# A change to a kernel

A Trainium2 kernel in Tile for eight cores. Each change is traced through the code before it is run; then its result is given, and at the end why.

## The inputs

From the reference program:

~~~python
kernel_name = 'mk_seq_preln_d1_jaxref_r8_e4fd31'
_drawn_inputs = setup_float32
def setup_float32(seed: int=0):
    np.random.seed(seed)
    _w = jnp.asarray
    def _L0_attn_setup():
        import jax, jax.numpy as jnp
        import numpy as np
        HIDDEN = 256
        NUM_HEADS = 16
        HEAD_DIM = 128
        WINDOW = 128
        ROPE_THETA = 10000.0
        B, L = (1, 512)
        def _apply_rotary(x, cos, sin):
            d2 = x.shape[-1] // 2
            x1, x2 = (x[..., :d2], x[..., d2:])
            return jnp.concatenate([x1 * cos - x2 * sin, x2 * cos + x1 * sin], axis=-1)
        key = jax.random.key(0)
        k0, k1, k2, k3, k4 = jax.random.split(key, 5)
        s = 1.0 / np.sqrt(HIDDEN)
        return {'hidden_states': jax.random.normal(k0, (B, L, HIDDEN), dtype=jnp.float32), 'wq': jax.random.normal(k1, (HIDDEN, NUM_HEADS * HEAD_DIM), dtype=jnp.float32) * s, 'wk': jax.random.normal(k2, (HIDDEN, NUM_HEADS * HEAD_DIM), dtype=jnp.float32) * s, 'wv': jax.random.normal(k3, (HIDDEN, NUM_HEADS * HEAD_DIM), dtype=jnp.float32) * s, 'wo': jax.random.normal(k4, (NUM_HEADS * HEAD_DIM, HIDDEN), dtype=jnp.float32) * s}
    _L0_attn_in = _L0_attn_setup()
    def _L0_ffn_setup():
        import jax, jax.numpy as jnp
        import numpy as np
        EPS = 1e-08
        def _bit_quant(w):
            scale = jnp.maximum(jnp.mean(jnp.abs(w)), EPS)
            w_ternary = jnp.clip(jnp.round(w / scale), -1.0, 1.0)
            return w + jax.lax.stop_gradient(w_ternary - w)
        key = jax.random.key(0)
        k = jax.random.split(key, 5)
        emb, dff = (256, 1024)
        B, S = (4, 256)
        x = jax.random.normal(k[0], (B, S, emb), dtype=jnp.float32)
        w1 = jax.random.normal(k[1], (dff, emb), dtype=jnp.float32) * 0.02
        b1 = jax.random.normal(k[2], (dff,), dtype=jnp.float32) * 0.02
        w2 = jax.random.normal(k[3], (emb, dff), dtype=jnp.float32) * 0.02
        b2 = jax.random.normal(k[4], (emb,), dtype=jnp.float32) * 0.02
        return {'x': x, 'w1': w1, 'b1': b1, 'w2': w2, 'b2': b2}
    _L0_ffn_in = _L0_ffn_setup()
    _d = {'L0_attn_hidden_states': _L0_attn_in['hidden_states'], 'L0_attn_wq': _L0_attn_in['wq'], 'L0_attn_wk': _L0_attn_in['wk'], 'L0_attn_wv': _L0_attn_in['wv'], 'L0_attn_wo': _L0_attn_in['wo'], 'L0_ffn_w1': _L0_ffn_in['w1'], 'L0_ffn_b1': _L0_ffn_in['b1'], 'L0_ffn_w2': _L0_ffn_in['w2'], 'L0_ffn_b2': _L0_ffn_in['b2']}
    _x0 = _d['L0_attn_hidden_states']
    _d['L0_attn_hidden_states'] = jax.random.normal(jax.random.fold_in(jax.random.key(0), 1), (1, 1024, 256), dtype=_x0.dtype)
    del _x0
    return _d
def setup_float32(seed=0):
    import zlib
    import numpy as np
    out = dict(_drawn_inputs(seed))
    spreads = {}
    factors = {'L0_ffn_b1': 42.62, 'L0_ffn_b2': 64.0}
    for name, (base, spread) in spreads.items():
        noise = np.random.default_rng([zlib.crc32(name.encode()), seed]).standard_normal(out[name].shape)
        drawn = base * np.exp(spread * noise) if base else spread * noise
        out[name] = jnp.asarray(drawn.astype(out[name].dtype))
    for name, factor in factors.items():
        out[name] = (out[name] * factor).astype(out[name].dtype)
    return out
def setup_inputs():
    return {k: jnp.asarray(v).astype(jnp.bfloat16) for k, v in setup_float32(0).items()}
~~~

## The kernel

This version passes the check below.

~~~python
import numpy as np
import ml_dtypes
import concourse.bass as bass
from concourse import mybir
from concourse.libnrt import (
    PhysicalAddress,
    get_dma_mask_from_physical,
    logical_to_physical_core_id,
)
BF = mybir.dt.bfloat16
F32 = mybir.dt.float32
ALU = mybir.AluOpType
ACT = mybir.ActivationFunctionType
AX = mybir.AxisListType
ET = mybir.EngineType
EPS = 1e-5
NEG = -1e30
SCALE = 128 ** -0.5
ALL = ("core_a", "core_b", "hbm")
def input_shard_spec():
    return {
        "L0_attn_hidden_states": (None, ("core_a", "core_b"), None),
        "L0_attn_wq": (None, "hbm"),
        "L0_attn_wk": (None, "hbm"),
        "L0_attn_wv": (None, "hbm"),
        "L0_attn_wo": ("hbm", None),
        "L0_ffn_w1": (ALL, None),
        "L0_ffn_w2": (None, ALL),
    }
def _tables():
    inv = 1.0 / 10000.0 ** (np.arange(0, 128, 2, dtype=np.float64) / 128)
    f = inv[:, None, None] * np.arange(1024, dtype=np.float64).reshape(4, 256)
    t = np.stack([np.cos(f), np.sin(f), -np.sin(f)], axis=2)
    return np.concatenate([t, t], axis=0).astype(ml_dtypes.bfloat16)
def _masks():
    q = np.arange(128)[:, None]
    k = np.arange(128)[None, :]
    prev = np.where(k > q, 0.0, NEG)
    diag = np.where(k <= q, 0.0, NEG)
    return np.concatenate([prev, diag, np.full((128, 128), NEG), diag], axis=1).astype(ml_dtypes.bfloat16)
def _sel():
    return np.repeat(np.eye(8), 128, axis=1).astype(ml_dtypes.bfloat16)
def kernel(tc, ins, outs):
    nc = tc.nc
    x = ins["L0_attn_hidden_states"]
    wq, wk, wv, wo = (ins["L0_attn_" + n] for n in ("wq", "wk", "wv", "wo"))
    w1, b1, w2, b2 = (ins["L0_ffn_" + n] for n in ("w1", "b1", "w2", "b2"))
    out = outs[0]
    cs_d = nc.inline_tensor(_tables(), "rope_table")
    mk_d = nc.inline_tensor(_masks(), "mask_table")
    id_d = nc.inline_tensor(np.eye(128, dtype=ml_dtypes.bfloat16), "ident_table")
    se_d = nc.inline_tensor(_sel(), "sel_table")
    from contextlib import ExitStack
    with ExitStack() as es:
        cp = es.enter_context(tc.tile_pool(name="const", bufs=1))
        wp = es.enter_context(tc.tile_pool(name="work", bufs=3))
        sp = es.enter_context(tc.tile_pool(name="small", bufs=8))
        pp = es.enter_context(tc.tile_pool(name="psum", bufs=1, space=bass.MemoryType.PSUM))
        def ps_tile(name, shape=(128, 512), dt=F32, tag="mm", bufs=3):
            return pp.tile(list(shape), dt, name=name, tag=tag, bufs=bufs)
        es.enter_context(tc.manual_schedule(engines={ET.PE, ET.Activation, ET.DVE, ET.Pool, ET.SP}))
        xt = cp.tile([128, 2, 256], BF, name="xt")
        nc.sync.dma_start(out=xt[:], in_=x.rearrange("b (t p) d -> p (b t) d", p=128))
        wf_sb = cp.tile([128, 2, 256], BF, name="wf_sb")
        nc.scalar.dma_start(out=wf_sb[:, 0, :], in_=w1[:, :])
        nc.scalar.dma_start(
            out=wf_sb[:, 1, :].rearrange("p (t f) -> p t f", t=2), in_=w2.rearrange("(t p) f -> p t f", p=128)
        )
        ident = cp.tile([128, 128], BF, name="ident")
        nc.sync.dma_start(out=ident[:], in_=id_d[:])
        cs = cp.tile([128, 3, 256], BF, name="cs")
        mask1 = cp.tile([128, 256], BF, name="mask1")
        wq_sb = cp.tile([128, 2, 2, 512], BF, name="wq_sb")
        wk_sb = cp.tile([128, 2, 2, 512], BF, name="wk_sb")
        wv_sb = cp.tile([128, 2, 2, 512], BF, name="wv_sb")
        def load_w(dst, src, n):
            nc.sync.dma_start(
                out=dst[:, n], in_=src.rearrange("(k p) n -> p k n", p=128)[:, :, n * 512:(n + 1) * 512]
            )
        load_w(wk_sb, wk, 0)
        load_w(wq_sb, wq, 0)
        mask0 = cp.tile([128, 256], BF, name="mask0")
        for arm in tc.SwitchCoreId([ET.SP], n=512):
            rank = arm.logical % 8
            nc.sync.dma_start(out=cs[:], in_=cs_d[:, rank // 2])
            nc.sync.dma_start(out=mask0[:], in_=mk_d[:, 256:512] if rank < 2 else mk_d[:, 0:256])
        nc.sync.dma_start(out=mask1[:], in_=mk_d[:, 0:256])
        load_w(wv_sb, wv, 0)
        load_w(wq_sb, wq, 1)
        load_w(wk_sb, wk, 1)
        wo_sb = cp.tile([128, 8, 256], BF, name="wo_sb")
        b1_sb = cp.tile([8, 128], BF, name="b1_sb")
        nc.sync.dma_start(out=b1_sb[:], in_=b1.rearrange("(t p) -> t p", p=128))
        b2_sb = cp.tile([1, 256], BF, name="b2_sb")
        nc.sync.dma_start(out=b2_sb[:], in_=b2.rearrange("(o d) -> o d", o=1))
        sel = cp.tile([8, 1024], BF, name="sel")
        nc.sync.dma_start(out=sel[:], in_=se_d[:])
        def late_load(i):
            if i == 0:
                nc.gpsimd.memset(wv_sb[0:1, 1, 0, 0:2], 0.0)
                load_w(wv_sb, wv, 1)
            else:
                nc.gpsimd.memset(wo_sb[0:1, 4 * i - 4, 0:2], 0.0)
                for h in range(4 * i - 4, 4 * i, 2 // i):
                    hs = slice(h, h + 2 // i)
                    nc.sync.dma_start(out=wo_sb[:, hs], in_=wo.rearrange("(h p) d -> p h d", p=128)[:, hs])
        wsum = cp.tile([128, 2], F32, name="wsum")
        wsplit = cp.tile([128, 3, 2], BF, name="wsplit")
        wsum_r = cp.tile([128, 8, 6], BF, name="wsum_r")
        fsend = cp.tile([128, 512], BF, name="fsend")
        fT = cp.tile([128, 8, 512], BF, name="fT")
        ysend = cp.tile([128, 256], BF, name="ysend")
        yown = cp.tile([128, 256], BF, name="yown")
        yrecv = cp.tile([128, 256], BF, name="yrecv")
        zsend = cp.tile([128, 256], BF, name="zsend")
        kh = [cp.tile([128, 2, 128], BF, name="kh%d" % p) for p in range(4)]
        vh = [cp.tile([128, 512], BF, name="vh%d" % n) for n in range(2)]
        gath = [cp.tile([128, 4, 256], BF, name="gath%d" % t) for t in range(2)]
        flag = cp.tile([128, 4], F32, name="flag")
        dum = cp.tile([128, 512], BF, name="dum")
        epsc = cp.tile([128, 1], F32, name="epsc")
        nc.vector.memset(epsc[:], EPS)
        nc.vector.memset(dum[:], 0.0)
        ones = cp.tile([128, 128], BF, name="ones")
        nc.vector.memset(ones[:], 1.0)
        one1 = cp.tile([1, 128], BF, name="one1")
        nc.vector.memset(one1[:], 1.0)
        cc = es.enter_context(
            tc.collective(
                replica_groups=[list(range(8))],
                shared_outs=[wsum_r[:], fT[:], yrecv[:]] + [t[:] for t in gath + kh + vh],
                sems=14,
            )
        )
        s_w, s_f, s_y, s_z0, s_z1, s_z2, *s_h = cc.sems
        s_k, s_v, s_done, s_zdone = s_h[:4], s_h[4:6], s_h[6], s_h[7]
        def route(arm, r):
            me = int(arm) % 128
            rank = arm.logical % 8
            dst = logical_to_physical_core_id(arm.logical - rank + r, arm.node_id_4)
            pa = PhysicalAddress.from_phys(dst, node_id=arm.node_id_4)
            return dict(pid=pa.pnc, routing_id=pa.rid, dma_engine_mask=get_dma_mask_from_physical(me, dst))
        def warm(n, src, tag, w=512):
            wps = ps_tile("wps", tag=tag, bufs=1)
            for _ in range(n):
                nc.tensor.matmul(wps[:, 0:w], dum[:, 0:128], src[:, 0:w], start=True, stop=True)
        nc.scalar.preload_act_table_set("abs_reciprocal_sqrt_and_small")
        parity = nc.scalar.partition_id() % 2
        warm(8, dum[:], "s0")
        junk = cp.tile([128, 256], BF, name="junk")
        def w_abs(i):
            nc.scalar.activation(out=junk[:], in_=wf_sb[:, i, :], func=ACT.Abs, accum_out=wsum[:, i:i + 1])
        rest = cp.tile([128, 2], F32, name="rest")
        def send_sums():
            for t in range(3):
                cur = wsum if t == 0 else rest
                nc.gpsimd.tensor_copy(out=wsplit[:, t, :], in_=cur[:])
                if t < 2:
                    nc.gpsimd.tensor_tensor(out=rest[:], in0=cur[:], in1=wsplit[:, t, :], op=ALU.subtract)
            cc.remote_dma_broadcast_einops(
                wsum_r[:], wsplit[:].rearrange("p a b -> p (a b)"), remote_sem=s_w, local_sem=s_done,
                repeat="R p f -> S p R f",
            )
        def stats(src, n):
            st = sp.tile([128, n, 6], F32, name="bnst")
            mv = cp.tile([128, n, 2], F32, name="bnmv%d" % n)
            for t in range(n):
                nc.vector.bn_stats(out=st[:, t, :], in_=src[:, t, :])
            for t in range(n):
                nc.vector.bn_aggr(out=mv[:, t, :], in_=st[:, t, :])
            return mv
        def rstd_ln(mv, n):
            rs = cp.tile([128, n], F32, name="rstd%d" % n)
            for t in range(n):
                nc.scalar.activation(
                    out=rs[:, t:t + 1], in_=mv[:, t, 1:2], func=ACT.Abs_reciprocal_sqrt, bias=epsc[:]
                )
            return rs
        def normalize(dst, src, mv, rs, t):
            nc.vector.tensor_scalar(
                out=dst, in0=src, scalar1=mv[:, t, 0:1], scalar2=rs[:, t:t + 1], op0=ALU.subtract, op1=ALU.mult
            )
        for arm in tc.SwitchCoreId([ET.Pool], n=512):
            rank = arm.logical % 8
            nc.gpsimd.memset(flag[:, 1:2], 1.0 - rank % 2)
            nc.gpsimd.memset(flag[:, 2:3], 1.0 * (rank % 2))
        for t in range(2):
            nc.gpsimd.memset(gath[t][:].rearrange("p a b -> p (a b)").bitcast(F32), 0.0)
        def to_next(dst, src, sem):
            for arm in tc.SwitchCoreId([ET.Pool], n=512):
                to = route(arm, (arm.logical % 8 + 2) % 8)
                if to["dma_engine_mask"].bit_count() == 16:
                    to["dma_engine_mask"] = 0xFF00 if arm.logical % 2 else 0x00FF
                assert to["dma_engine_mask"].bit_count() == 8
                cc.remote_dma(dst, src, remote_sem=sem, local_sem=s_done, **to)
        dsel = cp.tile([128, 2, 128], BF, name="dsel")
        xn = cp.tile([128, 2, 256], BF, name="xn")
        xnT = cp.tile([128, 2, 256], BF, name="xnT")
        def x_tr(t, tag="mm", bufs=3):
            ps = ps_tile("tp", (128, 2, 128), BF, tag=tag, bufs=bufs)
            for k in range(2):
                nc.tensor.transpose(ps[:, k, :], xn[:, t, k * 128:(k + 1) * 128], ident[:])
            return ps
        def x_ev(t, ps, on_act=False):
            (nc.scalar.copy if on_act else nc.vector.tensor_copy)(out=xnT[:, :, t * 128:(t + 1) * 128], in_=ps[:])
        mv = stats(xt[:], 2)
        rs = rstd_ln(mv, 2)
        w_abs(0)
        for t in range(2):
            nc.vector.tensor_scalar(
                out=dsel[:, t, :], in0=ident[:], scalar1=flag[:, 1 + t:2 + t], scalar2=None, op0=ALU.mult
            )
        for t in range(2):
            normalize(xn[:, t, :], xt[:, t, :], mv, rs, t)
        nident = cp.tile([128, 128], BF, name="nident")
        nc.vector.tensor_scalar(out=nident[:], in0=ident[:], scalar1=-1.0, scalar2=None, op0=ALU.mult)
        tp1 = x_tr(0)
        tp2 = x_tr(1)
        w_abs(1)
        x_ev(0, tp1, on_act=True)
        send_sums()
        x_ev(1, tp2)
        v_sb = cp.tile([128, 2, 1024], BF, name="v_sb")
        oT = cp.tile([128, 8, 256], BF, name="oT")
        y_ps = ps_tile("y_ps", (128, 2, 256), tag="y", bufs=1)
        yflat = y_ps[:].rearrange("p a b -> p (a b)")
        V = {}
        def v_mm(n, t, dst=None):
            ps = ps_tile("vps")[:] if dst is None else dst
            V[n, t] = ps
            for k in range(2):
                nc.tensor.matmul(
                    ps, xnT[:, k, t * 128:(t + 1) * 128], wv_sb[:, n, k], start=(k == 0), stop=(k == 1)
                )
        def v_ev(n, t):
            nc.scalar.copy(out=v_sb[:, t, n * 512:(n + 1) * 512], in_=V[n, t])
        def v_at(p, hh, blk):
            h = 2 * p + hh
            if blk < 0:
                return vh[h // 4][:, h % 4 * 128:h % 4 * 128 + 128]
            return v_sb[:, blk, h * 128:h * 128 + 128]
        QK, PQ, PK = {}, {}, {}
        def proj(dst, w, hp, ab):
            for k in range(2):
                for hh in range(2):
                    c = ((hp % 2) * 2 + hh) * 128 + ab * 64
                    nc.tensor.matmul(
                        dst[hh * 64:hh * 64 + 64], w[:, hp // 2, k, c:c + 64], xnT[:, k, :], start=(k == 0), stop=(k == 1)
                    )
        def q_mm(hp):
            QK[hp] = wp.tile([128, 2, 512], BF, name="qk")
            PQ[hp] = ps_tile("psq", (128, 2, 256))
            for ab in range(2):
                proj(PQ[hp][:, ab, :], wq_sb, hp, ab)
        def q_ev(hp):
            nc.scalar.copy(out=QK[hp][:, :, 256:512], in_=PQ[hp][:])
        def own(w, off, tag, bufs):
            ps = []
            for ab in range(2):
                ps.append(ps_tile("ps0", (128, 256), tag=tag if bufs > 1 else tag % ab, bufs=bufs))
                proj(ps[ab][:], w, 0, ab)
            for ab in range(2):
                (nc.vector.tensor_copy if ab == 0 and off == 0 else nc.scalar.copy)(out=QK[0][:, ab, off:off + 256], in_=ps[ab][:])
        def k_mm(hp):
            PK[hp] = ps_tile("psk", (128, 2, 256))
            for ab in range(2):
                proj(PK[hp][:, ab, :], wk_sb, hp, ab)
        def k_ev(hp):
            nc.scalar.copy(out=QK[hp][:, :, 0:256], in_=PK[hp][:])
        T1, T2, QR = {}, {}, {}
        def rope_t1(hp, e, lo=0, hi=512):
            if hp not in T1:
                T1[hp] = wp.tile([128, 2, 512], BF, name="t1", bufs=2)
            g = (hi - lo) // 256
            tab = cs[:, 0, :].unsqueeze(1).unsqueeze(1).broadcast_to([128, 2, g, 256])
            o, i = (t[:, :, lo:hi].rearrange("p a (g n) -> p a g n", g=g) for t in (T1[hp], QK[hp]))
            e.tensor_tensor(out=o, in0=i, in1=tab, op=ALU.mult)
        def rope_t2(hp, e, abs_=(1, 0), lo=0, hi=512):
            if hp not in T2:
                T2[hp] = wp.tile([128, 2, 512], BF, name="t2", bufs=2)
            g = (hi - lo) // 256
            for ab in abs_:
                o, i = (t.rearrange("p (g n) -> p g n", g=g) for t in (T2[hp][:, ab, lo:hi], QK[hp][:, 1 - ab, lo:hi]))
                tab = cs[:, 2 - ab, :].unsqueeze(1).broadcast_to([128, g, 256])
                e.tensor_tensor(out=o, in0=i, in1=tab, op=ALU.mult)
        def rope_add(hp, lo=0, hi=512):
            if hp not in QR:
                QR[hp] = wp.tile([128, 4, 2, 128], BF, name="qr", bufs=4)
            g = (hi - lo) // 128
            t1, t2 = (t[hp][:, :, lo:hi].rearrange("p a (g n) -> p a g n", g=g) for t in (T1, T2))
            nc.vector.tensor_tensor(
                out=QR[hp][:, lo // 128:hi // 128].rearrange("p g a n -> p a g n"), in0=t1, in1=t2, op=ALU.add
            )
        def k_send(hp):
            to_next(kh[hp][:], QR[hp][:, 1], s_k[hp])
        def k_recv(hp):
            cc.wait_inc(s_k[hp], 8, acquire=[kh[hp][:]])
        def v_send(n):
            to_next(vh[n][:], v_sb[:, 1, n * 512:(n + 1) * 512], s_v[n])
        def v_recv(n):
            cc.wait_inc(s_v[n], 8, acquire=[vh[n][:]])
        S, ST, SM, NM, P, PN = {}, {}, {}, {}, {}, {}
        def s_mm(hp, js=(1, 0), tag="s"):
            qr = QR[hp]
            if tag == "h" or 1 in js:
                ST[hp] = [ps_tile("s_ps%d" % hh, (128, 2, 256), tag="%s%d" % (tag, hh), bufs=1) for hh in range(2)]
            st = ST[hp]
            for j in js:
                S[hp, j] = [st[hh][:, j, :] for hh in range(2)]
                if j == 1:
                    parts = [(0, 256, qr[:, 0:2])]
                else:
                    parts = [(128, 256, qr[:, 0:1]), (0, 128, kh[hp][:].unsqueeze(1))]
                one_by_one = j == 0 and tag == "s"
                for who in ((0,), (1,)) if one_by_one else ((0, 1),):
                    for lo, hi, keys in parts:
                        if lo == 0 and j == 0 and who[0] == 0:
                            k_recv(hp)
                        for ab in range(2):
                            for hh in who:
                                b = hh * 64
                                nc.tensor.matmul(
                                    S[hp, j][hh][:, lo:hi], qr[b:b + 64, 2 + j, ab, :], keys[b:b + 64, :, ab, :],
                                    start=(ab == 0), stop=(ab == 1),
                                )
        def row_max(u):
            p, j = u
            for hh in range(2):
                if j == 0 or p == 0:
                    sm = S[u][hh]
                else:
                    sm = wp.tile([128, 256], F32, name="sm", bufs=6)[:]
                nm = sp.tile([128, 1], F32, name="nm")
                nc.vector.tensor_tensor_reduce(
                    out=sm, in0=S[u][hh], in1=(mask0 if j == 0 else mask1)[:], scale=-SCALE, scalar=3e38,
                    op0=ALU.add, op1=ALU.min, accum_out=nm[:],
                )
                SM[u, hh], NM[u, hh] = sm, nm
        def exp(u):
            P[u] = wp.tile([128, 2, 256], BF, name="p", bufs=4), sp.tile([128, 2], F32, name="l")
            p, l = P[u]
            for hh in range(2):
                nc.scalar.activation(
                    out=p[:, hh, :], in_=SM[u, hh], func=ACT.Exp, bias=NM[u, hh][:], scale=-1.0,
                    accum_out=l[:, hh:hh + 1],
                )
        RL = {}
        def recip(u):
            RL[u] = sp.tile([128, 2], F32, name="rl")
            nc.vector.reciprocal(out=RL[u][:], in_=P[u][1][:])
        def scale(u, hhs=(0, 1)):
            if u not in PN:
                PN[u] = wp.tile([128, 2, 256], BF, name="pn", bufs=4)
            for hh in hhs:
                nc.vector.tensor_scalar(
                    out=PN[u][:, hh, :], in0=P[u][0][:, hh, :], scalar1=RL[u][:, hh:hh + 1], scalar2=None, op0=ALU.mult
                )
        def scale_pool(u):
            PN[u] = wp.tile([128, 2, 256], BF, name="pn", bufs=4)
            nc.gpsimd.tensor_tensor(
                out=PN[u][:], in0=P[u][0][:], in1=RL[u][:].unsqueeze(2).to_broadcast([128, 2, 256]), op=ALU.mult
            )
        PT, HB = {}, {}
        def p_tr(u):
            if u == (3, 1):
                HB[u] = ps_tile("hb", (128, 512))
            else:
                HB[u] = ps_tile("hb", (128, 512), tag="h%d" % u[1], bufs=1)
            dst = HB[u][:, 256:512].bitcast(BF).rearrange("p (a b) -> p a b", a=4)
            for hh in range(2):
                for kb in range(2):
                    nc.tensor.transpose(dst[:, 2 * hh + kb, :], PN[u][:, hh, kb * 128:(kb + 1) * 128], ident[:])
        def p_ev(u, on_act=False):
            pT = wp.tile([128, 4, 128], BF, name="pT")
            src = HB[u][:, 256:512].bitcast(BF).rearrange("p (a b) -> p a b", a=4)
            (nc.scalar.copy if on_act else nc.vector.tensor_copy)(out=pT[:], in_=src)
            PT[u] = pT
        def pv(u):
            p, j = u
            for hh in range(2):
                for kb in range(2):
                    nc.tensor.matmul(
                        HB[u][:, hh * 128:(hh + 1) * 128], v_at(p, hh, j + kb - 1), PT[u][:, 2 * hh + kb, :],
                        start=(hh == 0 and kb == 0), stop=(hh == 1 and kb == 1),
                    )
        def o_ev(u):
            p, j = u
            nc.scalar.copy(
                out=oT[:, 2 * p:2 * p + 2, j * 128:(j + 1) * 128],
                in_=HB[u][:, 0:256].rearrange("p (a b) -> p a b", a=2),
            )
        def wo_mm(u, hhs=(0, 1)):
            p, j = u
            for hh in hhs:
                nc.tensor.matmul(
                    y_ps[:, j, :], oT[:, 2 * p + hh, j * 128:(j + 1) * 128], wo_sb[:, 2 * p + hh, :],
                    start=(u == (0, 1) and hh == 0), stop=(u == (3, 0) and hh == 1),
                )
        def norm1(u, hh):
            PN[u, hh] = wp.tile([128, 256], BF, name="pn1", bufs=4)
            nc.vector.tensor_scalar(
                out=PN[u, hh][:], in0=P[u][0][:, hh, :], scalar1=RL[u][:, hh:hh + 1], scalar2=None, op0=ALU.mult
            )
        def p_tr1(u, hh, tag="mm", bufs=3):
            HB[u, hh] = ps_tile("hc", (128, 512), tag=tag, bufs=bufs)
            dst = HB[u, hh][:, 256:384].bitcast(BF).rearrange("p (a b) -> p a b", a=2)
            for kb in range(2):
                nc.tensor.transpose(dst[:, kb, :], PN[u, hh][:, kb * 128:(kb + 1) * 128], ident[:])
        def p_ev1(u, hh, on_act=False):
            PT[u, hh] = wp.tile([128, 2, 128], BF, name="pT1", bufs=4)
            src = HB[u, hh][:, 256:384].bitcast(BF).rearrange("p (a b) -> p a b", a=2)
            (nc.scalar.copy if on_act else nc.vector.tensor_copy)(out=PT[u, hh][:], in_=src)
        def pv1(u, hh):
            p, j = u
            for kb in range(2):
                nc.tensor.matmul(
                    HB[u, hh][:, 0:128], v_at(p, hh, j + kb - 1), PT[u, hh][:, kb, :], start=(kb == 0), stop=(kb == 1)
                )
        def o_ev1(u, hh, on_dve=False):
            p, j = u
            (nc.vector.tensor_copy if on_dve else nc.scalar.copy)(out=oT[:, 2 * p + hh, j * 128:(j + 1) * 128], in_=HB[u, hh][:, 0:128])
        thr = cp.tile([128, 2], F32, name="thr")
        nthr = cp.tile([128, 2], F32, name="nthr")
        gt = cp.tile([128, 2, 256], BF, name="gt")
        lt = cp.tile([128, 2, 256], BF, name="lt")
        wtot = cp.tile([128, 2], F32, name="wtot")
        TPS = {}
        def ffn_tot():
            cc.wait_inc(s_w, 16, acquire=[wsum_r[:]])
            TPS[0] = yflat[:, 0:48]
            nc.tensor.matmul(TPS[0], ones[:], wsum_r[:].rearrange("p r c -> p (r c)"), start=True, stop=True)
        def ffn_wtot():
            nc.vector.tensor_reduce(
                out=wtot[:], in_=TPS[0].rearrange("p (r c) -> p c r", c=2), op=ALU.add, axis=AX.X
            )
        def ffn_thr():
            nc.gpsimd.tensor_scalar(out=thr[:], in0=wtot[:], scalar1=0.5 / 262144, scalar2=0.5e-8, op0=ALU.mult, op1=ALU.max)
            nc.gpsimd.tensor_scalar(out=nthr[:], in0=wtot[:], scalar1=-0.5 / 262144, scalar2=-0.5e-8, op0=ALU.mult, op1=ALU.min)
        def tern(dst, i, limit, op, e=nc.gpsimd):
            e.tensor_scalar(out=dst[:, i], in0=wf_sb[:, i], scalar1=limit[:, i:i + 1], scalar2=None, op0=op)
        FT = {}
        def ffn_tr():
            FT[0] = ps_tile("ftp", (128, 2, 2, 128))
            for i in range(2):
                for t in range(2):
                    for src in (gt, lt):
                        nc.tensor.matmul(
                            FT[0][:, i, t, :], src[:, i, t * 128:(t + 1) * 128], (ident if src is gt else nident)[:],
                            start=(src is gt), stop=(src is lt),
                        )
        def ffn_ev():
            nc.vector.tensor_copy(out=fsend[:], in_=FT[0][:].rearrange("p a b c -> p (a b c)"))
        def ffn_send():
            cc.remote_dma_broadcast_einops(
                fT[:], fsend[:], remote_sem=s_f, local_sem=s_done, repeat="R p f -> S p R f"
            )
        def filler(n, dst=None):
            dst = ps_tile("wps") if dst is None else dst
            for _ in range(n):
                nc.tensor.matmul(dst, dum[:, 0:128], dum[:], start=True, stop=True)
        QK[0] = wp.tile([128, 2, 512], BF, name="qk")
        own(wk_sb, 0, "mm", 3)
        own(wq_sb, 256, "h%d", 1)
        rope_t2(0, nc.gpsimd, (0,), 0, 256)
        rope_t2(0, nc.gpsimd, (0,), 256, 512)
        rope_t2(0, nc.vector, (1,), 0, 256)
        rope_t1(0, nc.vector, 0, 256)
        rope_t2(0, nc.vector, (1,), 256, 512)
        rope_t1(0, nc.vector, 256, 512)
        rope_add(0, 0, 256)
        k_send(0)
        rope_add(0, 256, 512)
        q_mm(1)
        q_ev(1)
        k_mm(1)
        k_ev(1)
        nc.scalar.preload_act_table_set("exp_and_others")
        rope_t2(1, nc.gpsimd, (1,))
        late_load(0)
        rope_t2(1, nc.gpsimd, (0,))
        rope_t1(1, nc.vector, 256, 512)
        s_mm(0, (1,))
        q_mm(2)
        s_mm(0, (0,), "h")
        ffn_tot()
        k_mm(2)
        v_mm(0, 1)
        a, b = (0, 1), (0, 0)
        row_max(a)
        exp(a)
        rope_t1(1, nc.vector, 0, 256)
        row_max(b)
        exp(b)
        ffn_wtot()
        recip(a)
        ffn_thr()
        tern(gt, 0, thr, ALU.is_gt)
        q_ev(2)
        scale(a)
        p_tr(a)
        recip(b)
        k_ev(2)
        v_ev(0, 1)
        v_mm(0, 0, yflat)
        v_ev(0, 0)
        rope_add(1)
        k_send(1)
        rope_t2(2, nc.gpsimd, (1, 0), 256, 512)
        v_send(0)
        late_load(1)
        late_load(2)
        rope_t2(2, nc.gpsimd, (1, 0), 0, 256)
        p_ev(a)
        scale(b)
        s_mm(1, (1,))
        p_tr(b)
        q_mm(3)
        pa, pb, a, b = a, b, (1, 1), (1, 0)
        row_max(a)
        exp(a)
        s_mm(1, (0,))
        pv(pa)
        k_mm(3)
        q_ev(3)
        rope_t2(3, nc.gpsimd, (1, 0), 256, 512)
        rope_t1(2, nc.vector)
        p_ev(pb)
        row_max(b)
        exp(b)
        recip(a)
        rope_add(2)
        k_send(2)
        o_ev(pa)
        v_recv(0)
        pv(pb)
        o_ev(pb)
        k_ev(3)
        tern(gt, 1, thr, ALU.is_gt)
        rope_t2(3, nc.gpsimd, (1, 0), 0, 256)
        v_mm(1, 1)
        v_ev(1, 1)
        v_send(1)
        scale(a, (0,))
        recip(b)
        scale(a, (1,))
        s_mm(2, (1,))
        p_tr(a)
        v_mm(1, 0)
        scale(b)
        p_tr(b)
        tern(lt, 0, nthr, ALU.is_lt)
        ppa, ppb, pa, pb, a, b = pa, pb, a, b, (2, 1), (2, 0)
        row_max(a)
        exp(a)
        p_ev(pa)
        s_mm(2, (0,))
        pv(pa)
        wo_mm(ppa)
        wo_mm(ppb)
        p_ev(pb, on_act=True)
        rope_t1(3, nc.vector)
        row_max(b)
        exp(b)
        o_ev(pa)
        recip(a)
        rope_add(3)
        k_send(3)
        pv(pb)
        o_ev(pb)
        v_ev(1, 0)
        scale(a, (0,))
        recip(b)
        scale(a, (1,))
        s_mm(3, (1,))
        p_tr(a)
        scale_pool(b)
        ppa, ppb, pa, pb, a, b = pa, pb, a, b, (3, 1), (3, 0)
        row_max(a)
        exp(a)
        s_mm(3, (0,))
        tern(lt, 1, nthr, ALU.is_lt, nc.vector)
        ffn_tr()
        p_ev(pa)
        p_tr(pb)
        pv(pa)
        wo_mm(ppa)
        wo_mm(ppb)
        row_max(b)
        exp(b)
        recip(a)
        ffn_ev()
        ffn_send()
        p_ev(pb)
        v_recv(1)
        pv(pb)
        norm1(a, 0)
        p_tr1(a, 0)
        norm1(a, 1)
        p_tr1(a, 1, "s0", 1)
        recip(b)
        o_ev(pa)
        o_ev(pb)
        p_ev1(a, 0, on_act=True)
        wo_mm(pa)
        for hh in range(2):
            norm1(b, hh)
            p_tr1(b, hh)
        p_ev1(a, 1)
        p_ev1(b, 0, on_act=True)
        p_ev1(b, 1)
        pv1(a, 0)
        pv1(a, 1)
        wo_mm(pb, (0,))
        pv1(b, 0)
        pv1(b, 1)
        wo_mm(pb, (1,))
        o_ev1(a, 0)
        o_ev1(a, 1, on_dve=True)
        o_ev1(b, 0)
        o_ev1(b, 1, on_dve=True)
        wo_mm(a)
        wo_mm(b)
        for dst, tile in ((ysend, 1 - parity), (yown, parity)):
            nc.scalar.copy(out=dst[:].unsqueeze(1), in_=y_ps[:, bass.ds(tile, 1), :])
        nc.scalar.preload_act_table_set("abs_reciprocal_sqrt_and_small")
        for arm in tc.SwitchCoreId([ET.Pool], n=512):
            r = arm.logical % 8
            cc.remote_dma(yrecv[:], ysend[:], remote_sem=s_y, **route(arm, r ^ 1))
        yz0 = ps_tile("yz", (128, 256), tag="s1", bufs=1)
        yz1 = [ps_tile("yz", (128, 128), tag=t, bufs=1) for t in ("h1", "s0")]
        yc = ps_tile("yc", (128, 256), tag="h0", bufs=1)
        parts = [(yz0, 0, 256), (yc, 0, 256), (yz1[0], 0, 128), (yz1[1], 128, 256)]
        h_ps = [ps_tile("h_ps", (128, 2, 128)) for _ in range(3)]
        h_ps.append(ps_tile("h_ps", (128, 2, 128), tag="y", bufs=1))
        def bias1(i):
            nc.tensor.matmul(
                h_ps[i][:].rearrange("p a b -> p (a b)"), b1_sb[:], sel[:, i * 256:(i + 1) * 256], start=True, stop=False
            )
        def add_tiles(which, src, start=False):
            for ps, lo, hi in which:
                for t in range(2):
                    nc.tensor.matmul(ps[:], dsel[:, t, :], src(t)[:, lo:hi], start=(start and t == 0), stop=False)
        def recv(which, src=yrecv):
            for ps, lo, hi in which:
                nc.tensor.matmul(ps[:], ident[:], src[:, lo:hi], start=False, stop=(src is yrecv and hi - lo == 256))
        tile_x = lambda t: xt[:, t, :]
        add_tiles(parts, tile_x, True)
        recv(parts, yown)
        cc.wait_inc(s_y, 16, acquire=[yrecv[:]])
        recv(parts)
        ybf = cp.tile([128, 256], BF, name="ybf")
        nc.scalar.copy(out=ybf[:], in_=yc[:])
        for i in range(4):
            bias1(i)
        for ps, lo, hi in parts[2:]:
            nc.tensor.matmul(ps[:], one1[:], b2_sb[:, lo:hi], start=False, stop=False)
        cc.wait_inc(s_f, 16, acquire=[fT[:]])
        x2 = cp.tile([128, 1, 256], BF, name="x2")
        warm(2, ysend, "h0", 256)
        mv = stats(yz0[:].unsqueeze(1), 1)
        rs = rstd_ln(mv, 1)
        nc.scalar.preload_act_table_set("gelu_and_others")
        x2T = cp.tile([128, 2, 128], BF, name="x2T")
        normalize(x2[:, 0, :], ybf[:], mv, rs, 0)
        tps = [ps_tile("tp", (128, 128), BF, tag=t, bufs=1) for t in ("h0", "s1")]
        for k in range(2):
            nc.tensor.transpose(tps[k][:], x2[:, 0, k * 128:(k + 1) * 128], ident[:])
            nc.vector.tensor_copy(out=x2T[:, k, :], in_=tps[k][:])
        hT = cp.tile([128, 8, 128], BF, name="hT")
        def ffn1(i, k):
            for f in range(2):
                nc.tensor.matmul(
                    h_ps[i][:, f, :], fT[:, i * 2 + f, k * 128:(k + 1) * 128], x2T[:, k, :],
                    start=False, stop=(f == 1 and k == 1),
                )
            if k == 1:
                nc.scalar.activation(out=hT[:, i * 2:i * 2 + 2, :], in_=h_ps[i][:], func=ACT.Gelu)
        def ffn2(c, fs):
            for f in fs:
                nc.tensor.matmul(
                    yz1[c][:], hT[:, f, :], fT[:, f, 256 + c * 128:384 + c * 128], start=False, stop=(f == 7)
                )
            if 7 in fs:
                nc.scalar.copy(out=zsend[:, c * 128:(c + 1) * 128], in_=yz1[c][:])
        for i, k in ((0, 0), (0, 1), (1, 0), (1, 1), (2, 0), (2, 1), (3, 0), (3, 1)):
            ffn1(i, k)
        for i in range(4):
            for c in range(2):
                ffn2(c, range(2 * i, 2 * i + 2))
        def sem_of(rank):
            return s_z0 if rank < 4 else (s_z1, s_z2)[rank % 2]
        cc.wait_inc(
            s_done,
            48 + 2 * nc.gpsimd.remote_dma_broadcast_local_sem_inc,
            acquire_for_writing=[v_sb[:], wsplit[:], fsend[:]] + [QR[p][:] for p in range(4)],
            block_collective=True,
        )
        for arm in tc.SwitchCoreId([ET.Pool], n=512):
            rank = arm.logical % 8
            if rank > 0:
                half = rank // 4
                to = route(arm, 0)
                for c in range(2):
                    cs_ = slice(c * 128, (c + 1) * 128)
                    cc.remote_dma(
                        gath[half][:, rank % 4, cs_], zsend[:, cs_], remote_sem=sem_of(rank),
                        local_sem=s_zdone, **to
                    )
                cc.wait_inc(s_zdone, 2 * to["dma_engine_mask"].bit_count(), acquire_for_writing=[zsend[:]])
            else:
                for sem, rs, got in (
                    (s_z0, (1, 2, 3), gath[0][:]), (s_z1, (4, 6), gath[1][:, 0:4:2]), (s_z2, (5, 7), gath[1][:, 1:4:2])
                ):
                    total = 0
                    for r in rs:
                        src = logical_to_physical_core_id(arm.logical + r, arm.node_id_4)
                        total += 2 * get_dma_mask_from_physical(src, int(arm) % 128).bit_count()
                    cc.wait_inc(sem, total, acquire=[got])
        orr = out.rearrange("b (r p) d -> p (b r) d", p=128)
        nc.sync.dma_start(out=orr[:, 0:1], in_=zsend[:].unsqueeze(1))
        nc.sync.dma_start(out=orr[:, 1:4], in_=gath[0][:, 1:4])
        nc.scalar.dma_start(out=orr[:, 4:8:2], in_=gath[1][:, 0:4:2])
        nc.sync.dma_start(out=orr[:, 5:8:2], in_=gath[1][:, 1:4:2])
~~~

## The check

Each version is built for the chip and then run in the instruction-level simulator with its race detector on. The run must end, and the outputs must be finite and agree with the reference within bounds. A version can fail by a data race, a semaphore race, a deadlock, NaN or inf, wrong values, a read of memory that it has not written, or a refusal by the build. The simulator fills memory that was never written with NaN and refuses most reads of bytes that still belong to an earlier tile. Tile gives a tile its slot at its first write; tiles of one tag take their slots in the order in which the code first writes them, while other ready work may be reordered; a deadlock over slots is found when the kernel is built. The race detector takes semaphore waits and drains, with what follows from them, as order. Queue order serves between TensorE's matmuls and transposes, except in the row-tile case below; on another engine it does not order a compute instruction's write after an earlier compute instruction's read, whatever the distance. It also counts as data races, when nothing orders them, two engines on one PSUM bank and 32-partition quadrant, reads included; two matmuls from different row tiles of one tiling mode into one bank and quadrant; and two Pool instructions in which different Q7 cores both read or both write the same 16 partitions, the cores being counted from each operand's start partition. A wait on an engine's compute instruction covers its earlier compute instructions. Most reads of SBUF or PSUM bytes last written under another tensor's name are refused, padding included.

## Change 1, to the kernel above

~~~diff
--- before.py
+++ after.py
@@ -449,7 +449,7 @@
                             start=(src is gt), stop=(src is lt),
                         )
         def ffn_ev():
-            nc.vector.tensor_copy(out=fsend[:], in_=FT[0][:].rearrange("p a b c -> p (a b c)"))
+            nc.gpsimd.tensor_copy(out=fsend[:], in_=FT[0][:].rearrange("p a b c -> p (a b c)"))
         def ffn_send():
             cc.remote_dma_broadcast_einops(
                 fT[:], fsend[:], remote_sem=s_f, local_sem=s_done, repeat="R p f -> S p R f"
@@ -590,17 +590,17 @@
         recip(a)
         ffn_ev()
         ffn_send()
-        p_ev(pb)
-        v_recv(1)
-        pv(pb)
         norm1(a, 0)
         p_tr1(a, 0)
         norm1(a, 1)
         p_tr1(a, 1, "s0", 1)
+        p_ev(pb)
+        v_recv(1)
+        pv(pb)
         recip(b)
         o_ev(pa)
+        p_ev1(a, 0, on_act=True)
         o_ev(pb)
-        p_ev1(a, 0, on_act=True)
         wo_mm(pa)
         for hh in range(2):
             norm1(b, hh)
~~~

### Trace

1. The diff, hunk by hunk.
- Hunk 1: the copy in `ffn_ev` moves from `nc.vector` to `nc.gpsimd`. It reads `FT[0]` and writes `fsend`; shapes are unchanged.
- Hunk 2, first part: `p_ev(pb)`, `v_recv(1)`, `pv(pb)` move after `norm1(a, 0)`, `p_tr1(a, 0)`, `norm1(a, 1)`, `p_tr1(a, 1, "s0", 1)`. Touched: PSUM tags "mm", "s0", "h0"; SBUF tags "pn1", "pT"; semaphore `s_v[1]`; `vh[1]`.
- Hunk 2, second part: `p_ev1(a, 0, on_act=True)` and `o_ev(pb)` swap on ScalarE. Touched: tag "pT1", `oT`, `HB[a, 0]`, `HB[pb]`.

2. Hunk 1, the source operand. In which memory does `FT[0]` lie? `ffn_tr` has `FT[0] = ps_tile("ftp", (128, 2, 2, 128))`. `ps_tile` returns `pp.tile(list(shape), dt, name=name, tag=tag, bufs=bufs)`, and `pp` is `tc.tile_pool(name="psum", bufs=1, space=bass.MemoryType.PSUM)`. The tile is 2·2·128 = 512 float32 per partition, 2 KiB, one bank of tag "mm". It is written by `nc.tensor.matmul(FT[0][:, i, t, :], ...)`, whose output is PSUM.

3. Hunk 1, the engine. The new line is `nc.gpsimd.tensor_copy(out=fsend[:], in_=FT[0][:].rearrange("p a b c -> p (a b c)"))`. The `rearrange` changes the view, not the memory. Is a PSUM input legal on this engine? The Trainium skill, page "PSUM — Partial Sum Buffer", states that GpSimd can neither read nor write PSUM, and that any GpSimd operation with a PSUM operand fails the compiler back end's verifier. The engine is named explicitly, so no engine choice is left to Tile. `ffn_ev()` is called unconditionally after `recip(a)`, outside any `SwitchCoreId` arm, so the instruction is traced for every core. The operand is illegal, and the build refuses it.

4. Hunk 1, the destination. `fsend` is `cp.tile([128, 512], BF, name="fsend")` in SBUF, 512 elements against 512, and a legal Pool output. Its reader is the broadcast in `ffn_send`, a read after write on a tracked tile. The fault lies in the input alone.

5. Hunk 2, values. Here `a = (3, 1)`, `b = (3, 0)`, `pa = (2, 1)`, `pb = (2, 0)`. `norm1(a, hh)` reads `P[a]` and `RL[a]`, written by `exp(a)` and `recip(a)`, both still above. `p_ev(pb)` reads `HB[pb][:, 256:512]`, written by `p_tr(pb)` above. `pv(pb)` with p = 2, j = 0 calls `v_at(2, hh, kb - 1)`: for kb = 0, blk = -1, h = 4 or 5, giving `vh[1]`. `v_recv(1)` moved with it and still stands directly before, so `cc.wait_inc(s_v[1], 8, acquire=[vh[1][:]])` covers that read. Its count and its single sender `v_send(1)` are unchanged.

6. Hunk 2, PSUM slots. Tag "mm" has 3 slots. First writes around the hunk: `PK[3]`, `V[1, 1]`, `V[1, 0]`, `FT[0]`, then `HB[a, 0]`, `HB[b, 0]`, `HB[b, 1]`. The moved `p_ev`, `pv` and `o_ev` allocate nothing in "mm", so this sequence is as before. `HB[a, 0]` finds a slot, since `V[1, 1]` and `V[1, 0]` were released by `v_ev`, leaving only `FT[0]`. `HB[b, 1]` needs the slot of `FT[0]`, released by `ffn_ev` earlier in program order. `p_tr1(a, 1, "s0", 1)` needs the one "s0" slot, held by `ST[3][0]`. Its readers: `row_max(a)`, `row_max(b)` (in place, as j = 0) and `exp(b)`, all above the hunk. None depends on `pv(pb)`, so hoisting the transpose makes no cycle.

7. Hunk 2, SBUF slots. "pn1" has 4 buffers for four tiles, and "pT1" 4 for four. "pT" has the pool's 3; `p_ev(pb)` makes the sixth tile (units (0,1), (0,0), (1,1), (1,0), (2,1), (2,0)) and needs at most the third, read by `pv` of (1,1), long above. That closes.

8. The ScalarE swap. `p_ev1(a, 0)` reads `HB[a, 0][:, 256:384]` after `p_tr1(a, 0)`; `o_ev(pb)` reads `HB[pb][:, 0:256]` after `pv(pb)` and precedes `wo_mm(pb, (0,))`. The banks are of tags "mm" and "h0", distinct tiles, and the outputs `pT1` and `oT` are distinct. No read has moved above its writer.

9. Weighing. The reordering of hunk 2 keeps every writer and the `s_v[1]` wait before its reader and leaves the slot sequences intact. Hunk 1 gives a GpSimd instruction a PSUM source, which is certain on every schedule and is met at the build, before any simulation. The forecast is a refusal by the build at the `tensor_copy` in `ffn_ev`.

Verdict before the run: the build refuses it (chance of passing: 2 in 100).

### Result

The version was refused by the build.

~~~text
ValueError: I-5754 (InstTensorCopy): ins[0], tensor 'ftp_5720', is in PSUM, which the Pool engine (nc.gpsimd) cannot read or write, and the compiler refuses it. Issue this instruction on nc.vector or nc.scalar, or give it a tensor in SBUF
~~~

## Why change 1 failed

Another version passed the same check. Against the failing version:

~~~diff
--- before.py
+++ after.py
@@ -449,7 +449,7 @@
                             start=(src is gt), stop=(src is lt),
                         )
         def ffn_ev():
-            nc.gpsimd.tensor_copy(out=fsend[:], in_=FT[0][:].rearrange("p a b c -> p (a b c)"))
+            nc.scalar.copy(out=fsend[:], in_=FT[0][:].rearrange("p a b c -> p (a b c)"))
         def ffn_send():
             cc.remote_dma_broadcast_einops(
                 fT[:], fsend[:], remote_sem=s_f, local_sem=s_done, repeat="R p f -> S p R f"
@@ -563,10 +563,13 @@
         exp(b)
         o_ev(pa)
         recip(a)
+        tern(lt, 1, nthr, ALU.is_lt, nc.vector)
         rope_add(3)
         k_send(3)
         pv(pb)
         o_ev(pb)
+        ffn_tr()
+        ffn_ev()
         v_ev(1, 0)
         scale(a, (0,))
         recip(b)
@@ -574,12 +577,11 @@
         s_mm(3, (1,))
         p_tr(a)
         scale_pool(b)
+        ffn_send()
         ppa, ppb, pa, pb, a, b = pa, pb, a, b, (3, 1), (3, 0)
         row_max(a)
         exp(a)
         s_mm(3, (0,))
-        tern(lt, 1, nthr, ALU.is_lt, nc.vector)
-        ffn_tr()
         p_ev(pa)
         p_tr(pb)
         pv(pa)
@@ -588,8 +590,6 @@
         row_max(b)
         exp(b)
         recip(a)
-        ffn_ev()
-        ffn_send()
         norm1(a, 0)
         p_tr1(a, 0)
         norm1(a, 1)
@@ -599,8 +599,8 @@
         pv(pb)
         recip(b)
         o_ev(pa)
+        o_ev(pb)
         p_ev1(a, 0, on_act=True)
-        o_ev(pb)
         wo_mm(pa)
         for hh in range(2):
             norm1(b, hh)
~~~

The message names an `InstTensorCopy` whose `ins[0]`, tensor 'ftp_5720', lies in PSUM. That name comes from `FT[0] = ps_tile("ftp", (128, 2, 2, 128))` in `ffn_tr`, and `ps_tile` allocates from `pp`, the pool opened with `space=bass.MemoryType.PSUM`. The change made `ffn_ev` read that tile with `nc.gpsimd.tensor_copy(out=fsend[:], in_=FT[0][:].rearrange("p a b c -> p (a b c)"))`. The `rearrange` alters the view only, so the Pool engine is given a PSUM input.

The deciding rule is stated by the message: the Pool engine cannot read or write PSUM, and the compiler refuses such an instruction. The Trainium skill, page "PSUM — Partial Sum Buffer", agrees: only TensorE, VectorE and ScalarE reach PSUM. In the kernel that passed before the change, the same tile and the same view were read by `nc.vector.tensor_copy`, on an engine that may read PSUM.

The passing version replaces the line with `nc.scalar.copy(out=fsend[:], in_=FT[0][:].rearrange("p a b c -> p (a b c)"))`. This cures the fault: the same 2·2·128 = 512 elements per partition go to `fsend` through ScalarE, one of the two engines that the message proposes. The reordering in the second hunk of the change has no part in the message; the refused version itself was not run in the simulator.

On a chip. The build refuses this version, so no program exists and nothing reaches a chip.

The trace in hindsight. The forecast was right. Steps 2 and 3 decided it: `FT[0]` was traced through `ps_tile` to the PSUM pool, and the GpSimd copy was found to have an illegal input. The "mm" sequence, the four "pn1" and four "pT1" tiles and the sixth "pT" tile all recount as given. Steps 5 to 8 are not settled by this result, because the build stopped at the `tensor_copy` in `ffn_ev`; the exact order of the refused version, with `p_ev1(a, 0, on_act=True)` before `o_ev(pb)`, was not run.

To carry over. When a change moves a copy or elementwise instruction to `nc.gpsimd`, follow each operand back to the pool that allocates it; a tile from a PSUM pool, such as a matmul result, must be read by VectorE or ScalarE.
